# A change to a kernel

A Trainium2 kernel in raw Bass for eight cores. Each change is traced through the code before it is run; then its result is given, and at the end why.

## The inputs

From the reference program:

~~~python
kernel_name = 'mk_early_fusion_d2_tok_img768_r4_0912c6'
~~~

The reference program's inputs, by name, type and shape, before any split over the cores:

~~~text
x: float32 [32, 3, 64, 64]
txt: float32 [32, 77, 192]
L0_tok_W: float32 [192, 768]
L0_tok_b: float32 [192]
L0_attn_qkv_weight: float32 [576, 192]
L0_attn_qkv_bias: float32 [576]
L0_attn_proj_weight: float32 [192, 192]
L0_attn_proj_bias: float32 [192]
L0_ffn_gate_w: float32 [8, 192]
L0_ffn_shared_gate: float32 [2, 768, 192]
L0_ffn_shared_up: float32 [2, 768, 192]
L0_ffn_shared_down: float32 [2, 192, 768]
L0_ffn_routed_gate: float32 [8, 768, 192]
L0_ffn_routed_up: float32 [8, 768, 192]
L0_ffn_routed_down: float32 [8, 192, 768]
L1_attn_W_in: float32 [192, 1548]
L1_attn_conv_w: float32 [4, 1548]
L1_attn_theta_raw: float32 [1, 1, 12, 64, 1]
L1_attn_w_int_raw: float32 [1, 1, 6, 2, 64, 1]
L1_attn_decay_slopes: float32 [12]
L1_attn_score_scale: float32 [12]
L1_attn_score_bias: float32 [12]
L1_attn_phase_scale: float32 [12]
L1_attn_gated_norm_weight: float32 [1536]
L1_attn_W_readout: float32 [12, 128, 384]
L1_attn_W_gate: float32 [192, 1536]
L1_attn_W_out: float32 [2304, 192]
L1_ffn_ln1_g: float32 [192]
L1_ffn_ln1_b: float32 [192]
L1_ffn_qkv_w: float32 [576, 192]
L1_ffn_proj_w: float32 [192, 192]
L1_ffn_proj_b: float32 [192]
L1_ffn_ln2_g: float32 [192]
L1_ffn_ln2_b: float32 [192]
L1_ffn_gate_w: float32 [8, 192]
L1_ffn_gate_b: float32 [8]
L1_ffn_w1: float32 [8, 768, 192]
L1_ffn_b1: float32 [8, 768]
L1_ffn_w2: float32 [8, 192, 768]
L1_ffn_b2: float32 [8, 192]
~~~

## The kernel

This version passes the check below. Parts that the changes do not touch are left out, as marked.

~~~python
from contextlib import ExitStack, contextmanager
import numpy as np
import concourse.bass as bass
from concourse import mybir
F32 = mybir.dt.float32
BF16 = mybir.dt.bfloat16
I32 = mybir.dt.int32
ALU = mybir.AluOpType
ACT = mybir.ActivationFunctionType
X = mybir.AxisListType.X
NCORES = 8
BALL, NP_, NTXT, D = 32, 16, 77, 192
B = BALL // NCORES
L = NP_ + NTXT
T = B * L
TP = 124
TPG = 3
SPG = 4
GT = TP * TPG
G = T // GT
NTILE = T // TP
D1 = D - 128
KP = 768
HEADS, HD = 12, 16
HID, NE = 768, 8
IC = HID // 128
assert GT == SPG * L and G * GT == T and G == 1
class Core:
    def __init__(self, nc, ctx):
# ... lines 30 to 33 left out
        self.x0 = self.sb(ctx, "x0", [128, T])
        self.x1 = self.sb(ctx, "x1", [128, T])
# ... lines 36 to 42 left out
        self.kbd = self.sb(ctx, "kbd", [128, HEADS // 4, SPG, 4, L])
        self.vo = self.sb(ctx, "vo", [L, SPG, HEADS, HD + 1])
        self.PS = ctx.enter_context(nc.psum_tensor("PS", [128, 8, 512], F32))
    def sb(self, ctx, name, shape, dt=F32):
        return ctx.enter_context(self.nc.sbuf_tensor(name, shape, dt))
    def keep_busy(self, pe, count, bank=7):
        unit = self.ident[:, :].bitcast(BF16)
        for _ in range(count):
            pe.matmul(self.PS[:, bank, 0:256], unit[:, 0:128], unit[:, :], start=True, stop=True)
# ... lines 52 to 75 left out
def embed(k, a, loads, mw, aw):
    nc = k.nc
    KC = KP // 128
    with k.phase() as ctx:
# ... lines 80 to 114 left out
        n_text = len([1 for q in range(B) for _ in rows_of(q * L + NP_, NTXT)])
# ... lines 116 to 121 left out
        with nc.Block() as block:
            @block.sync
            def _(sp):
                txt = a["txt"].rearrange("b l d -> (b l) d").rearrange("(p t) d -> p t d", t=NTT)
                def text(g):
                    at = slice(edges[g], edges[g + 1])
# ... lines 128 to 136 left out
                for q in range(B):
                    for row, p, t, n in rows_of(q * L + NP_, NTXT):
# ... lines 139 to 143 left out
                for q in range(B):
                    for row, p, t, n in rows_of(q * L, NP_):
# ... lines 146 to 148 left out
            def _(po):
                po.memset(k.kbd[:, :, :, :, :], 0.0)
                for u in range(SPG):
                    po.memset(k.vo[:, u, :, HD:HD + 1], 1.0)
            @block.vector
            def _(v):
# ... lines 155 to 157 left out
                v.memset(k.x1[D1:128, :], 0.0).then_inc(consts, 1)
                v.wait_ge(consts, 4)
                v.memset(k.x1[D1:D1 + 1, :], 1.0)
# ... lines 161 to 181 left out
                def largest(g):
# ... lines 183 to 186 left out
                    while hi - lo > 1:
                        h = (hi - lo) // 2
                        top = size_of(g, slice(hi - h, hi))
                        ins = v.tensor_tensor(top, top, size_of(g, slice(lo, lo + h)), ALU.max)
# ... lines 191 to 197 left out
                def largest_weight(c, n):
                    v.wait_ge(weight_in[c], 16)
                    v.tensor_reduce(k.wmax[0:n, c:c + 1], (aw.w0, aw.w1)[c][0:n, :], X, ALU.max, apply_absolute_value=True)
# ... lines 201 to 227 left out
            def _(pe):
# ... lines 229 to 242 left out
                turn(0, tok[0:TTP, NTT - 1, :], TTP, slice(0, TTP))
# ... lines 244 to 248 left out
                turn(1, mag[:, NPT - 1, :], 128, slice(TTP, TTP + 128)).then_inc(turned, 1)
                k.keep_busy(pe, 14, 0)
            @block.scalar
            def _(act):
# ... lines 253 to 258 left out
                def sizes(g):
                    lo, hi, p = groups[g]
                    act.wait_ge(rs_ready[g], 1)
                    for x in range(lo, hi):
                        at = x - lo if g == IMAGE else x
                        act.activation(size_of(g, slice(at, at + 1))[:, 0, :], tok[0:p, x, :], ACT.Abs,
                                       scale=rs[0:p, x:x + 1], bias=nb[0:p, x:x + 1]).then_inc(normed[g], 1)
# ... lines 266 to 270 left out
                for m in range(NPT):
                    act.wait_ge(mm, m + 1)
                    act.activation(tok[:, NTT + m, :], k.PS[:, m, 0:D], ACT.Copy).then_inc(ev, 1)
# ... lines 274 to 277 left out
                act.activation(k.x0[:, :], k.PS[:, 6, 0:GT], ACT.Copy)
                act.activation(k.x1[0:D1, :], k.PS[0:D1, 7, 0:GT], ACT.Copy)
                act.preload_act_table_set("natural_log_exp_and_others")
class Spread:
# ... lines 282 to 284 left out
    def sums(self, v, src, t):
        return v.bn_stats(self.st[:, t * 6:(t + 1) * 6], src[:, t * D:(t + 1) * D])
# ... lines 287 to 297 left out
class Norm:
    def __init__(self, k, ctx, tag, src, xt, keep=None, gain=None, spread=None, column=None, again=False):
        self.k, self.src, self.xt, self.keep, self.gain = k, src, xt, keep, gain
# ... lines 301 to 322 left out
    def vector(self, v, wait=None):
        mv, src = self.mv, self.src
        if not self.known:
            for t in range(NTILE):
                if wait is not None:
                    v.wait_ge(wait, t + 1)
                self.spread.sums(v, src, t).then_inc(self.stats, 1)
# ... lines 330 to 335 left out
        for t in range(NTILE):
            dst = self.xt[:, t, :] if self.keep is None else self.keep[:, t * D:(t + 1) * D]
            v.tensor_scalar(dst, src[:, t * D:(t + 1) * D], mv[:, t * 2:t * 2 + 1],
# ... lines 339 to 348 left out
    def root(self, act):
# ... lines 350 to 352 left out
        if self.again:
            act.activation(self.sd[:, :], var, ACT.Sqrt, scale=1.0 + 1e-5, bias=self.k.eps10[0:TP, :]).then_inc(self.sd_ready, 1)
            return
        act.activation(self.sd[:, :], var, ACT.Sqrt, bias=self.k.eps5[0:TP, :]).then_inc(self.sd_ready, 1)
    def rows_a(self, act):
# ... lines 358 to 361 left out
        if self.gain:
            act.activation(k.x0[:, :], k.PS[:, 0, 0:GT], ACT.Identity, scale=gb[:, 0:1], bias=gb[:, 1:2]).then_inc(self.x0_ready, 1)
        else:
            act.activation(k.x0[:, :], k.PS[:, 0, 0:GT], ACT.Copy).then_inc(self.x0_ready, 1)
    def rows_b(self, v):
# ... lines 367 to 370 left out
        if self.gain:
            v.tensor_scalar(k.x1[0:D1, :], k.PS[0:D1, 1, 0:GT], gb[0:D1, 2:3], gb[0:D1, 3:4], ALU.mult, ALU.add).then_inc(self.x1_ready, 1)
        else:
            v.tensor_copy(k.x1[0:D1, :], k.PS[0:D1, 1, 0:GT]).then_inc(self.x1_ready, 1)
# ... lines 375 to 377 left out
class AttentionWeights:
    def __init__(self, k, ctx, tag, w, proj, home=None):
        cols = w.shape[1]
        if home is None:
            home = [k.sb(ctx, tag + n, [128, cols + D]) for n in ("wp0", "wp1")]
        self.w0, self.p0 = home[0][:, 0:cols], home[0][:, cols:cols + D]
        self.w1, self.p1 = home[1][:, 0:cols], home[1][:, cols:cols + D]
        self.loads = [(self.w0[:, :], w[0:128, :]), (self.w1[:, :], w[128:256, :]), (self.p0[:, :], proj[0:128, :]),
                      (self.p1[:, :], proj[128:256, :])]
        self.w_in = nc_sem(k, tag + "w_in")
    def load(self, sp):
        for dst, src in self.loads:
            sp.dma_start(dst, src).then_inc(self.w_in, 16)
def attention(k, tag, resid, aw, spread, smooth=False, sync_work=None, pool_work=None, twice=None, twice_column=None):
# ... lines 392 to 406 stand in the diff
        rz = k.sb(ctx, tag + "rz", [L, 2, HEADS])
        o = k.sb(ctx, tag + "o", [L, 2, HEADS, HD])
        oT0 = k.sb(ctx, tag + "oT0", [128, GT])
        oT1 = k.sb(ctx, tag + "oT1", [128, GT])
        sm = k.sb(ctx, tag + "sm", [128, 16])
        outer = inner = None
        if twice:
            rows = qT[0:TP, 0:2, :].rearrange("p a n -> p (a n)")[:, 0:NTILE * D].rearrange("p (t d) -> p t d", d=D)
# ... lines 415 to 430 stand in the diff
            return k.PS[0:L, OB[u // 2], (u % 2) * D:(u % 2 + 1) * D]
        def result_of(u):
            return k.PS[0:L, OB[u % 2], 0:HEADS * VA]
        with nc.Block() as block:
            @block.sync
            def _(sp):
                if inner:
                    inner.load(sp)
                if sync_work:
                    sync_work(sp)
            @block.gpsimd
            def _(po):
                po.memset(oT1[D1:128, :], 0.0).then_inc(s["rows_set"], 1)
                po.wait_ge(s["rows_set"], 1)
                po.memset(oT1[D1:D1 + 1, :], 1.0).then_inc(s["ones_set"], 1)
                po.wait_ge(s["ones_set"], 1)
                if pool_work:
                    if smooth:
                        po.wait_ge(s["smoothed"], 4)
                    pool_work(po)
            @block.vector
            def _(v):
                if inner:
                    inner.vector(v)
# ... lines 455 to 457 left out
                if smooth:
# ... lines 459 to 469 left out
                    for c, n in enumerate((128, D1)):
                        v.tensor_scalar(sm[0:n, 12 + c:13 + c].bitcast(I32), sm[0:n, 10 + c:11 + c].bitcast(I32),
                                        -8388608, None, ALU.bitwise_and).then_inc(s["smooth_cs"], 1)
                    v.wait_ge(s["smooth_cs"], 4)
                    for c, n in enumerate((128, D1)):
                        v.reciprocal(sm[0:n, 14 + c:15 + c], sm[0:n, 12 + c:13 + c]).then_inc(s["smooth_inv"], 1)
                    v.wait_ge(s["smooth_inv"], 2)
                    for part in (slice(0, EARLY), slice(EARLY, WC)):
                        for c, (ww, n) in enumerate(((w0, 128), (w1, D1))):
# ... lines 479 to 489 stand in the diff
                    v.wait_ge(s["s_mm"], n + 1)
                    v.tensor_reduce(mx[:, h, :], scores_of(n), X, ALU.max).then_inc(s["mx_ready"], 1)
                    v.wait_ge(s["mx_ready"], n + 1)
                    after(v, "p_turned", n - RING + 1)
                    v.tensor_tensor(P[:, h, :, :], scores_of(n), mx[:, h, :].unsqueeze(2).to_broadcast([L, 4, L]),
                                    ALU.subtract).then_inc(s["s_free"], 1)
                def keep_v(u):
                    v.wait_ge(s["v_mm"], 2 * (u // 2 + 1))
                    v.tensor_copy(vo[:, u, :, 0:HD], values_of(u).rearrange("p (h d) -> p h d", d=HD)).then_inc(s["v_ev"], 1)
                def normalise(u):
                    h = u % 2
                    v.wait_ge(s["o_mm"], NC * (u + 1))
                    oo = result_of(u).rearrange("p (h d) -> p h d", d=VA)
                    v.reciprocal(rz[:, h, :], oo[:, :, HD]).then_inc(s["rz_ready"], 1)
                    v.wait_ge(s["rz_ready"], u + 1)
                    after(v, "o_turned", u - 1)
                    v.tensor_tensor(o[:, h, :, :], oo[:, :, 0:HD], rz[:, h, :].unsqueeze(2).to_broadcast([L, HEADS, HD]),
                                    ALU.mult).then_inc(s["o_ready"], 1)
                for c in range(NC):
                    keep_k(c)
                for u in range(SPG):
                    keep_v(u)
                for n in range(NU):
                    shift(n)
                    if n >= 5 and n % NC == 2:
                        normalise(n // NC - 1)
                normalise(SPG - 1)
                if outer:
                    v.wait_ge(outer.xt_ready, NTILE)
                for j in range(TPG):
                    v.wait_ge(s["y_mm"], j + 1)
                    r = resid[:, j * D:(j + 1) * D]
                    v.tensor_tensor(r, k.PS[0:TP, SB[j], 0:D], r, ALU.add).then_inc(s["y_added"], 1)
# ... lines 523 to 527 left out
            def _(act):
# ... lines 529 to 532 left out
                if smooth:
                    for c, n in enumerate((128, D1)):
                        for q, src in ((0, k.gmax), (2, k.wmax)):
                            act.activation(sm[0:n, 4 + q + c:5 + q + c], src[0:n, c:c + 1], ACT.Ln).then_inc(s["smooth_ln"], 1)
                    act.wait_ge(s["smooth_sum"], 4)
                    for c, n in enumerate((128, D1)):
                        act.activation(sm[0:n, 10 + c:11 + c], sm[0:n, 8 + c:9 + c], ACT.Exp).then_inc(s["smooth_exp"], 1)
                    act.wait_ge(s["smooth_inv"], 2)
                    for c, (xx, n) in enumerate(((k.x0, 128), (k.x1, D1))):
                        act.activation(xx[0:n, :], xx[0:n, :], ACT.Copy, scale=sm[0:n, 14 + c:15 + c]).then_inc(s["x_smoothed"], 1)
                ready(act)
# ... lines 544 to 557 stand in the diff
                    p = P[:, n % RING, :, :]
                    act.activation(p, p, ACT.Exp, scale=float(HD) ** -0.5).then_inc(s["p_ready"], 1)
                def turned_p(n):
                    act.wait_ge(s["p_turned"], n + 1)
                    after(act, "o_mm", n - RING + 1)
                    act.activation(PT[:, n % RING, :, :], k.PS[0:L, TB[n % 2], 0:4 * L].rearrange("p (j l) -> p j l", j=4),
                                   ACT.Copy).then_inc(s["pt_ready"], 1)
                def turned_out(u):
# ... lines 566 to 574 stand in the diff
                        turned_p(n - 1)
                    if n >= 7 and n % NC == 1:
                        turned_out(n // NC - 2)
                turned_p(NU - 1)
                turned_out(SPG - 2)
                turned_out(SPG - 1)
                act.preload_act_table(ACT.Sqrt)
            @block.tensor
            def _(pe):
                if inner:
                    k.keep_busy(pe, 10)
                    inner.tensor(pe)
                else:
                    k.keep_busy(pe, 26)
                ready(pe)
# ... lines 590 to 600 stand in the diff
                    pe.matmul(values_of(u), k.x1[:, t], w1[:, WQK:WC], start=False, stop=True).then_inc(s["v_mm"], 1)
# ... lines 602 to 619 stand in the diff
                def weigh(n):
                    u, c = divmod(n, NC)
                    pe.wait_ge(s["v_ev"], SPG)
                    pe.wait_ge(s["pt_ready"], n + 1)
                    after(pe, "o_ready", u - 1)
                    for j in range(4):
                        hd = 4 * c + j
                        ins = pe.matmul(result_of(u)[:, hd * VA:(hd + 1) * VA], PT[:, n % RING, j, :], vo[:, u, hd, :],
                                        start=True, stop=True)
                    ins.then_inc(s["o_mm"], 1)
                def turn_o(u):
                    pe.wait_ge(s["o_ready"], u + 1)
                    after(pe, "ot_ready", u)
# ... lines 633 to 643 stand in the diff
                    scores(n)
                for n in range(NU):
                    if n + 3 < NU:
                        scores(n + 3)
                    turn(n)
                    if n >= 1:
                        weigh(n - 1)
                    if n >= 6 and n % NC == 0:
                        turn_o(n // NC - 2)
                def project(j):
                    pe.wait_ge(s["ot_ready"], ((j + 1) * TP - 1) // L + 1)
                    t = slice(j * TP, (j + 1) * TP)
                    y = k.PS[0:TP, SB[j], 0:D]
# ... lines 657 to 660 left out
                turn_o(SPG - 2)
                pe.wait_ge(s["ones_set"], 1)
                project(0)
                turn_o(SPG - 1)
                project(1)
                project(2)
                k.keep_busy(pe, 10, TB[0])
SLOTS = 3
class ExpertBuffers:
    def __init__(self, k, ctx, tag, up, down, n_up, gate, gate_b=None):
        self.up, self.down, self.n_up = up, down, n_up
        self.xh = k.sb(ctx, tag + "xh", [128, T], BF16)
        self.xl = k.sb(ctx, tag + "xl", [128, T], BF16)
        self.xr = k.sb(ctx, tag + "xr", [128, T], BF16)
# ... lines 675 to 694 left out
    def load(self, sp, e):
        h = e % SLOTS
        for dst, src in ((self.f0[:, h, :], self.up[e, 0:128, :]),
# ... lines 698 to 701 left out
            sp.dma_start(dst, src).then_inc(self.w_in[h], 16)
    def high(self, full, h, cols):
        return full[:, h, cols].bitcast(BF16)[:, 1::2]
    def low(self, po, e):
        h = e % SLOTS
        every = slice(0, self.n_up)
# ... lines 708 to 710 left out
        po.tensor_tensor(self.dl[:, h, :], self.fd[:, h, :], self.high(self.fd, h, slice(0, IC * D)), ALU.subtract).then_inc(self.down_low, 1)
def nc_sem(k, name):
    return k.nc.alloc_semaphore(name)
class Router:
    def __init__(self, k, ctx, tag, cw, on_softmax, eb, norm, b2=None, n_cols=NE):
# ... lines 716 to 744 left out
    def logits(self, pe):
        k, eb = self.k, self.eb
        pe.wait_ge(eb.gate_in, 16 * eb.n_gate)
        for t in range(NTILE):
            y = k.PS[0:TP, self.BANK, t * NE:(t + 1) * NE]
            c = slice(t * TP, (t + 1) * TP)
            pe.matmul(y, k.x0[:, c], eb.g0[:, :], start=True, stop=False)
            ins = pe.matmul(y, k.x1[0:D1, c], eb.g1[:, :], start=False, stop=True)
# ... lines 753 to 764 left out
    def scalar(self, act):
        k, eb = self.k, self.eb
        act.activation(eb.xh[:, :], k.x0[:, :], ACT.Copy).then_inc(self.x_high, 1)
        act.wait_ge(self.norm.x1_ready, 1)
        act.activation(eb.xr[0:D1, :], k.x1[0:D1, :], ACT.Copy).then_inc(self.x_high, 1)
        act.wait_ge(self.l_mm, 1)
        act.activation(self.lg[:, :, :], k.PS[0:TP, self.BANK, 0:NTILE * NE].rearrange("p (t e) -> p t e", e=NE),
                       ACT.Copy).then_inc(self.l_ready, 1)
        act.wait_ge(self.shifted, 1)
        act.activation(self.pr[:, :, :], self.pr[:, :, :], ACT.Exp).then_inc(self.exp_ready, 1)
    def turned_weights(self, act):
        act.wait_ge(self.cw_turned, 1)
        act.activation(self.cwT[:, :], self.k.PS[0:NTILE * NE, self.BANK, 0:TP], ACT.Copy).then_inc(self.cwT_ready, 1)
# ... lines 778 to 781 left out
    def shift(self, v):
# ... lines 783 to 793 left out
        v.tensor_tensor(eb.xr[D1:2 * D1, :], k.x1[0:D1, :], eb.xr[0:D1, :], ALU.subtract).then_inc(self.x_low, 1)
# ... lines 795 to 806 left out
    def best(self, v, n):
        cand, oh = self.cand, (self.oh1, self.oh2)[n]
        src = self.pr if self.on_softmax else self.lg
        if n == 1:
            self.after(v, v.scalar_tensor_tensor(self.key[:, :, :], self.oh1[:, :, :], -1e30, src[:, :, :], ALU.mult, ALU.add))
            src = self.key
        self.after(v, v.tensor_reduce(self.r1[:, 3, :], src[:, :, :], X, ALU.max))
        self.after(v, v.tensor_tensor(cand[:, :, :], src[:, :, :], self.over(3), ALU.is_equal))
# ... lines 815 to 832 left out
def experts(k, tag, cw, n_exp, eb, gated, on_softmax, src, spread, out=None, gain=None, add_in=False, b1=None, b2=None, sync_more=None,
# ... lines 834 to 838 left out
    NCW = cw.shape[1] // NTILE
# ... lines 840 to 847 left out
    with k.phase(last=out is not None) as ctx:
# ... lines 849 to 853 left out
        norm = Norm(k, ctx, tag + "n_", src, sg[0:TP, :, :].rearrange("p a n -> p (a n)")[:, 0:NTILE * D].rearrange("p (t d) -> p t d", d=D),
# ... lines 855 to 870 left out
        with nc.Block() as block:
# ... lines 872 to 888 left out
            def _(po):
                if add_in:
                    po.tensor_tensor(k.H[:, :], k.H[:, :], src[:, :], ALU.add).then_inc(added, 1)
# ... lines 892 to 896 left out
            def _(pe):
                def first(e, c):
# ... lines 899 to 910 left out
                    for q in range(NQ):
                        w = slice(q * HID + c * 128, q * HID + (c + 1) * 128)
# ... lines 913 to 920 left out
                def second(e, c):
# ... lines 922 to 926 left out
                    w = slice(c * D, (c + 1) * D)
                    dh = eb.high(fd, h, w)
                    for j in range(TPG):
# ... lines 930 to 932 left out
                        t = slice(j * TP, (j + 1) * TP)
# ... lines 934 to 958 left out
            def _(act):
# ... lines 960 to 967 left out
                for e in range(n_exp):
                    for c in range(IC):
# ... lines 970 to 981 left out
                        act.activation(hi[:, c % NB, :], up_bank(n), ACT.Copy).then_inc(hi_ready, 1)
# ... lines 983 to 1042 left out
NWI = NZ - 1 + SPG
KV_AT = (1, 2, 3, 4, 5, 6)
Q_AT = ((7, 8), (9, 10), (11, 12))
assert len(KV_AT) == NKC == 6 and len(Q_AT) == NQC and NZ == 13
def heads_of(c):
    return 4 * (c // 2) + c % 2, 4 * (c // 2) + 2 + c % 2
class MixerWeights:
    def __init__(self, k, ctx, tag, a):
        sb = lambda n, shape: k.sb(ctx, tag + n, shape)
        self.wi0 = sb("wi0", [128, NWI * 128])
        self.wi1 = sb("wi1", [128, NWI * 128])
        self.wg0 = sb("wg0", [128, KH * 128])
        self.wg1 = sb("wg1", [128, KH * 128])
# ... lines 1056 to 1064 stand in the diff
        self.mean = sb("mean", [128, 1])
        self.sel_dram = a["c_sel"]
        self.small_loads = [(self.small[:, 0:NS + 3 * NKC], a["mm_small"])]
        self.readout_loads = [(self.nw[:, :], a["mm_nw"]), (self.wr[:, :, :, :], a["mm_wr"])]
        self.out_loads = [(self.wo[:, :, :], a["mm_wo"])]
        self.in_loads = [(self.wi0[:, :], a["mm_wi"][0:128, :]), (self.wi1[:, :], a["mm_wi"][128:256, :])]
        self.gate_loads = [(self.cwt[:, :, :], a["mm_cw"]),
                           (self.wg0[:, :], a["mm_wg"][0:128, :]), (self.wg1[:, :], a["mm_wg"][128:256, :])]
        self.loads = self.out_loads + self.in_loads + self.gate_loads
        self.w_in = nc_sem(k, tag + "w_in")
        self.small_in = nc_sem(k, tag + "small_in")
        self.readout_in = nc_sem(k, tag + "readout_in")
    def load_small(self, sp):
        for dst, src in self.small_loads:
            sp.dma_start(dst, src).then_inc(self.small_in, 16)
    def load_part(self, sp, part):
        for dst, src in (self.readout_loads, self.out_loads, self.in_loads, self.gate_loads)[part]:
            sp.dma_start(dst, src).then_inc(self.readout_in if part == 0 else self.w_in, 16)
    def scale(self, po):
# ... lines 1084 to 1091 left out
def mixer_setup(k, ctx, mw):
    par, hp, tw = mw.par, mw.hp, mw.tw
    s = {n: k.sem(ctx, "mm_" + n) for n in ("par_a", "par_v", "th_v", "tw_a", "par_ready", "tw_ready")}
    def scalar(act):
        act.preload_act_table_set("natural_log_exp_and_others")
        act.wait_ge(mw.small_in, 16 * len(mw.small_loads))
        act.activation(par[:, TH, :], par[:, TH, :], ACT.Exp, scale=-1.0).then_inc(s["par_a"], 1)
        act.activation(par[:, PSA, :], par[:, PSC, :], ACT.Abs).then_inc(s["par_a"], 1)
        act.activation(par[:, STH, :], par[:, PSC, :], ACT.Sign).then_inc(s["par_a"], 1)
        act.activation(hp[:, 3:4], hp[:, 2:3], ACT.Abs).then_inc(s["tw_a"], 1)
        act.activation(par[:, WINT, :], par[:, WINT, :], ACT.Exp).then_inc(s["par_a"], 1)
        act.wait_ge(s["tw_a"], 1)
        act.activation(hp[:, 4:5], hp[:, 3:4], ACT.Exp, scale=-1.0).then_inc(s["tw_a"], 1)
        act.wait_ge(s["tw_a"], 2)
        act.activation(hp[:, 5:6], hp[:, 4:5], ACT.Ln, bias=1.0).then_inc(s["par_a"], 1)
        act.wait_ge(s["tw_ready"], 1)
        act.activation(tw[:, :], tw[:, :], ACT.Exp, scale=hp[:, 7:8]).then_inc(s["tw_a"], 1)
        act.wait_ge(s["par_ready"], 2)
    def vector(v):
# ... lines 1111 to 1113 left out
        v.tensor_scalar(par[:, TH, :], par[:, TH, :], 1.0, None, ALU.add).then_inc(s["th_v"], 1)
        v.wait_ge(s["th_v"], 1)
        v.reciprocal(par[:, TH, :], par[:, TH, :]).then_inc(s["th_v"], 1)
        v.wait_ge(s["th_v"], 2)
        v.tensor_scalar(par[:, TH, :], par[:, TH, :], 2.999, 0.001, ALU.mult, ALU.add).then_inc(s["par_v"], 1)
        v.tensor_scalar(par[:, TMP, :], par[:, WINT, :], 1e-6, None, ALU.add).then_inc(s["par_v"], 1)
        v.scalar_tensor_tensor(hp[:, 6:7], hp[:, 2:3], 0.0, hp[:, 5:6], ALU.max, ALU.add).then_inc(s["par_v"], 1)
        v.wait_ge(s["par_v"], 3)
        v.reciprocal(par[:, TMP, :], par[:, TMP, :]).then_inc(s["par_v"], 1)
        v.tensor_scalar(hp[:, 7:8], hp[:, 6:7], -1.0, None, ALU.mult).then_inc(s["tw_ready"], 1)
        v.wait_ge(s["par_v"], 4)
        v.scalar_tensor_tensor(par[:, WINT, :], par[:, WINT, :], float(HH) ** -0.5, par[:, TMP, :], ALU.mult, ALU.mult).then_inc(s["par_v"], 1)
        v.scalar_tensor_tensor(par[:, NSTH, :], par[:, TH, :], -1.0, par[:, STH, :], ALU.mult, ALU.mult).then_inc(s["par_v"], 1)
        v.tensor_scalar(par[:, CBIAS, :], par[:, TH, :], -1.0, float(np.pi / 2), ALU.mult, ALU.add).then_inc(s["par_ready"], 1)
        v.wait_ge(s["par_v"], 6)
        v.tensor_scalar(par[:, STH, :], par[:, NSTH, :], -1.0, None, ALU.mult).then_inc(s["par_ready"], 1)
        v.tensor_scalar(par[:, TMP, :], par[:, PSA, :], -1.0, None, ALU.mult)
    return scalar, vector
def memory_mixer(k, tag, mw, spread, sync_work):
# ... lines 1133 to 1135 left out
    with k.phase() as ctx:
        wi0, wi1, wg0, wg1, wr, wo, cwt = mw.wi0, mw.wi1, mw.wg0, mw.wg1, mw.wr, mw.wo, mw.cwt
        par, hp, tw, ones, mean = mw.par, mw.hp, mw.tw, mw.ones, mw.mean
        sb = lambda n, *shape: k.sb(ctx, tag + n, [128, *shape])
        sel = sb("sel", NKC, SPG, 128)
# ... lines 1141 to 1151 left out
        z0, st, sa, pw, pd, iv = (sb(n, L) for n in ("z0", "st", "sa", "pw", "pd", "iv"))
        wk = sb("wk", 2, L)
# ... lines 1154 to 1157 left out
        gt = k.kbd[:, :, :, :, :].rearrange("p c s j l -> p (c s j l)").rearrange("p (c i n) -> p c i n", c=NKC, i=2)
# ... lines 1159 to 1172 left out
        EARLY = 4
        WB, RT, RO, SS, RB, OB = 2, 3, (0, 4), 7, 2, (6, 3)
        out_tile = lambda j: k.PS[0:TP, OB[j // 2], (j % 2) * D:(j % 2 + 1) * D]
        conv_out = lambda m: k.PS[:, CB[PLACE[m]], 0:(L if m == 0 else GT)]
# ... lines 1177 to 1191 left out
        with nc.Block() as block:
# ... lines 1193 to 1198 left out
            def _(pe):
# ... lines 1200 to 1202 left out
                def conv(m):
# ... lines 1204 to 1206 left out
                    if m == 0:
                        for q in range(SPG):
                            wc, t = slice(q * 128, (q + 1) * 128), slice(q * L, (q + 1) * L)
                            pe.matmul(conv_out(0), wi0[:, wc], k.x0[:, t], start=(q == 0), stop=False)
                            ins = pe.matmul(conv_out(0), wi1[:, wc], k.x1[:, t], start=False, stop=(q == SPG - 1))
                        ins.then_inc(s["z_mm"], 1)
                        return
                    wc = slice((m + SPG - 1) * 128, (m + SPG) * 128)
                    pe.matmul(conv_out(m), wi0[:, wc], k.x0[:, :], start=True, stop=False)
                    pe.matmul(conv_out(m), wi1[:, wc], k.x1[:, :], start=False, stop=True).then_inc(s["z_mm"], 1)
                def gate(g):
                    after(pe, "g_ready", GBPREV[g] + 1)
                    after(pe, "z_taken", GBTAKEN[g])
                    wc = slice(g * 128, (g + 1) * 128)
                    y = k.PS[:, GB[g], 0:GT]
                    pe.matmul(y, wg0[:, wc], k.x0[:, :], start=True, stop=False)
                    pe.matmul(y, wg1[:, wc], k.x1[:, :], start=False, stop=True).then_inc(s["g_mm"], 1)
                def spread(c, what):
# ... lines 1225 to 1231 left out
                    for q in range(SPG):
                        ins = pe.matmul(k.PS[:, (WB, RT)[what], q * L:(q + 1) * L], sel[:, c, q, :], wk[:, what, :], start=True, stop=True)
# ... lines 1234 to 1246 left out
                def readout(c, q):
# ... lines 1248 to 1254 left out
                    if q == 2:
                        for half in range(2):
                            at = slice(half * EX + 128, half * EX + EX)
                            for part in range(2):
                                for i in range(2):
                                    rows = slice(64 * i, 64 * i + 64)
                                    ins = pe.matmul(k.PS[rows, RO[n % 2] + half, 0:GT], wr[rows, c, part, at],
                                                    f[rows, c % 3, part, :], start=(part == 0), stop=(part == 1))
                                    if half == 1 and part == 1:
                                        ins.then_inc(s["ro_mm"], 1)
                        return
                    for part in range(2):
                        for i in range(2):
                            rows = slice(64 * i, 64 * i + 64)
                            ins = pe.matmul(k.PS[:, RO[n % 2] + i, 0:GT], wr[rows, c, part, q * EX:q * EX + 128],
                                            f[rows, c % 3, part, :], start=(part == 0), stop=(part == 1))
                            if part == 1:
                                ins.then_inc(s["ro_mm"], 1)
                def spread_scale():
                    pe.wait_ge(s["rs_ready"], 1)
                    for j in range(NTILE):
                        ins = pe.matmul(k.PS[:, RB, j * TP:(j + 1) * TP], rs[0:TP, j:j + 1].to_broadcast([TP, 128]),
                                        k.ident[0:TP, 0:TP], start=True, stop=True)
                    ins.then_inc(s["rsb_mm"], 1)
                def out_product(n, j):
# ... lines 1280 to 1283 left out
                    t = slice(j * TP, (j + 1) * TP)
# ... lines 1285 to 1339 left out
            def _(act):
# ... lines 1341 to 1344 left out
                def tap(m):
                    act.wait_ge(s["z_mm"], PLACE[m] + 1)
                    act.activation(zdst(m), conv_out(m), ACT.Copy, scale=cwt[:, m, KS - 1:KS]).then_inc(s["tap_a"], 1)
# ... lines 1348 to 1353 left out
                def softplus_start():
                    act.wait_ge(s["z0_ready"], 1)
                    act.activation(st[:, :], z0[:, :], ACT.Identity, scale=hp[:, 0:1], bias=hp[:, 1:2]).then_inc(s["sp_a"], 1)
                    act.wait_ge(s["sp_a"], 1)
                    act.activation(sa[:, :], st[:, :], ACT.Abs).then_inc(s["sp_a"], 1)
                def softplus_end():
                    act.wait_ge(s["sp_a"], 2)
                    act.activation(sa[:, :], sa[:, :], ACT.Exp, scale=-1.0).then_inc(s["sp_a"], 1)
# ... lines 1362 to 1366 left out
                def divide(c):
                    act.wait_ge(s["d_ready"], c + 1)
                    act.activation(r[:, c, :], dd[:, c, :], ACT.Ln, scale=-1.0).then_inc(s["r_a"], 1)
                    act.wait_ge(s["r_a"], c + 1)
                    act.activation(r[:, c, :], r[:, c, :], ACT.Exp, scale=-1.0).then_inc(s["r_ready"], 1)
                def trig(c):
                    if c < EARLY:
                        act.wait_ge(s["inv_ready"], c + 1)
                    else:
                        act.wait_ge(s["late_ready"], c - EARLY + 1)
                    after(act, "prod_ready", c - 1)
                    act.activation(cs[:, c % 2, 0, :], r[:, c, :], ACT.Sin, scale=par[:, TH, c:c + 1], bias=par[:, CBIAS, c:c + 1])
                    act.activation(cs[:, c % 2, 1, :], r[:, c, :], ACT.Sin, scale=par[:, NSTH, c:c + 1],
                                   bias=par[:, STH, c:c + 1]).then_inc(s["trig_ready"], 1)
# ... lines 1381 to 1388 left out
                def keep(c, q):
                    n = 3 * c + q
                    act.wait_ge(s["ro_mm"], 2 * n + 2)
                    if q < 2:
                        act.activation((zz, yg)[q][:, c, :, :], read_out(n), ACT.Copy).then_inc(s["kept"], 1)
                        return
                    act.activation(dr[:, c, :, :], read_out(n), ACT.Copy).then_inc(s["kept"], 1)
                def tanh(c):
                    act.wait_ge(s["gs_ready"], 2 * c + 1)
                    act.activation(yg[:, c, :, :], yg[:, c, :, :], ACT.Tanh, scale=0.5).then_inc(s["th_ready"], 1)
                    act.wait_ge(s["gs_ready"], 2 * c + 2)
                    act.activation(gr[:, c, :], gr[:, c, :], ACT.Tanh, scale=0.5).then_inc(s["th_ready"], 1)
# ... lines 1401 to 1473 left out
            def _(v):
# ... lines 1475 to 1479 left out
                def taps(m):
                    n = 1 if m == 0 else SPG
# ... lines 1482 to 1485 left out
                    for q in range(1, KS):
                        ins = v.scalar_tensor_tensor(zs[:, :, q:L], ps[:, :, 0:L - q], cwt[:, m, KS - 1 - q:KS - q], zs[:, :, q:L],
# ... lines 1488 to 1492 left out
                def weights():
# ... lines 1494 to 1496 left out
                    v.tensor_tensor(st[:, :], st[:, :], tw[:, :], ALU.mult).then_inc(s["sp_v"], 1)
# ... lines 1498 to 1508 left out
                    v.tensor_tensor(wk[:, 1, 1:L], pd[:, 0:L - 1], iv[:, 1:L], ALU.mult).then_inc(s["wk_ready"], 1)
                def weighted(c):
# ... lines 1511 to 1513 left out
                    v.scalar_tensor_tensor(zw[:, 0, :], zz[:, c, 0, :], par[:, WINT, c:c + 1], k.PS[:, WB, 0:GT],
                                           ALU.mult, ALU.mult).then_inc(s["zw_ready"], 1)
                def refine(c):
                    at = c - EARLY
# ... lines 1518 to 1550 left out
                def scaled_gate(c):
# ... lines 1552 to 1554 left out
                    rb = k.PS[:, RB, 0:GT].unsqueeze(1).to_broadcast([128, 2, GT])
                    v.tensor_tensor(yg[:, c, :, :], yg[:, c, :, :], rb, ALU.mult).then_inc(s["gs_ready"], 1)
                def scaled_rest(c):
                    v.wait_ge(s["kept"], 3 * c + 3)
                    v.tensor_tensor(gr[:, c, :], gr[:, c, :], k.PS[:, RB, 0:GT], ALU.mult).then_inc(s["gs_ready"], 1)
# ... lines 1560 to 1575 left out
                for c in range(NKC):
# ... lines 1577 to 1583 left out
                    if EARLY + c < NKC:
                        refine(EARLY + c)
# ... lines 1586 to 1606 left out
            def _(po):
                def divisor(c):
                    po.wait_ge(s["az_ready"], c + 1)
                    po.tensor_scalar(dd[:, c, :], dd[:, c, :], par[:, TMP, c:c + 1], -1.0, ALU.mult, ALU.add).then_inc(s["d_ready"], 1)
# ... lines 1611 to 1628 left out
                for c in range(EARLY):
# ... lines 1630 to 1633 left out
                po.memset(k.kbd[:, :, :, :, :], 0.0)
def program(nc, a, out):
    with ExitStack() as ctx:
# ... lines 1637 to 1639 left out
        with ExitStack() as part:
            eb = ExpertBuffers(k, part, "ex1_", a["ex1_up"], a["ex1_down"], 2 * HID, a["rt1_gate"])
            cw = k.sb(part, "cw1", [TP, NTILE * (NE + 2)])
            aw = AttentionWeights(k, part, "at1_", a["at1_w"], a["at1_proj"])
            def first_loads(sp):
                for dst, src in aw.loads[2:]:
                    sp.dma_start(dst, src).then_inc(aw.w_in, 16)
# ... lines 1647 to 1654 left out
            attention(k, "at1_", k.H, aw, spread, smooth=True, sync_work=expert_loads, pool_work=first_low)
            experts(k, "ex1_", cw, NE + 2, eb, True, True, k.H, spread, sync_more=mw.load_part, pool_more=mw.scale)
# ... lines 1657 to 1668 left out
            def second_loads(sp):
                eb.load_gate(sp)
                for e in range(SLOTS):
                    eb.load(sp, e)
            def second_low(po):
                for e in range(SLOTS):
                    eb.low(po, e)
            attention(k, "at2_", k.Zr, aw, spread, sync_work=second_loads, pool_work=second_low, twice=(a["ln1_g"], a["ln1_b"]), twice_column=inner_column)
            experts(k, "ex2_", cw, NE, eb, False, False, k.Zr, spread,
                    out=out.rearrange("b l d -> (b l) d").rearrange("(t p) d -> p t d", p=TP), gain=(a["ln2_g"], a["ln2_b"]), column=last_column, add_in=True, b1=a["ex2_b1"], b2=a["ex2_b2"])
# ... lines 1679 to 1690 stand in the diff
        if last is not None:
            rows[D] = last
        return rows
    a = {}
    a["patches"] = x["x"].reshape(BALL, 3, 4, 16, 4, 16).transpose(3, 5, 1, 0, 2, 4).reshape(KP, BALL * NP_)
    a["tokWT"] = x["L0_tok_W"].T
    a["tok_b"] = x["L0_tok_b"].reshape(1, D)
# ... lines 1698 to 1704 stand in the diff
    up = np.concatenate([x["L0_ffn_routed_up"], x["L0_ffn_shared_up"]])
    down = np.concatenate([x["L0_ffn_routed_down"], x["L0_ffn_shared_down"]])
    a["ex1_up"] = np.concatenate([gate, up], axis=1).transpose(0, 2, 1)
    a["ex1_down"] = down.transpose(0, 2, 1)
    pair = np.array([[heads_of(c)[i] * HH + f for i in range(2) for f in range(HH)] for c in range(NKC)])
    nk = KH * HH
    qcol = nk + KH + 2 * np.arange(KQ * HH).reshape(NQC, 128)
    def chunks(w):
        z = np.zeros(w.shape[:-1] + (NZ, 128), w.dtype)
        z[..., 0, 0:KH] = w[..., nk:nk + KH]
# ... lines 1715 to 1718 left out
    w = chunks(x["L1_attn_W_in"])
    each = np.zeros((D, SPG, SPG, 32), w.dtype)
    for q in range(SPG):
        each[:, q, q, 0:KH] = w[:, 0, 0:KH]
    a["mm_wi"] = full(np.concatenate([each.reshape(D, SPG * 128), w[:, 1:].reshape(D, (NZ - 1) * 128)], axis=1))
    w = chunks(x["L1_attn_conv_w"])
    w[:, 0] = np.tile(w[:, 0, 0:32], (1, SPG))
    a["mm_cw"] = w.transpose(2, 1, 0)
    ph = np.repeat(x["L1_attn_phase_scale"], HH)
    par = np.stack([x["L1_attn_theta_raw"].reshape(-1)[pair], x["L1_attn_w_int_raw"].reshape(-1)[pair],
# ... lines 1729 to 1736 stand in the diff
    a["mm_wg"] = full(x["L1_attn_W_gate"][:, by_part])
    w = x["L1_attn_W_readout"].reshape(KH * 2 * HH, 2 * EX)
    a["mm_wr"] = w[by_part].reshape(NKC, 2, 128, 2 * EX).transpose(2, 0, 1, 3)
    w = x["L1_attn_W_out"].reshape(KH, EX, D)
    by_chunk = w[[list(heads_of(c)) for c in range(NKC)]]
    rest = by_chunk[:, :, 128:].reshape(NKC, 1, 128, D)
    a["mm_wo"] = np.concatenate([by_chunk[:, :, :128], rest], axis=1).reshape(3 * NKC, 128, D).transpose(1, 0, 2)
    a["c_sel"] = np.zeros((128, NKC, SPG, 128), np.float32)
    for c in range(NKC):
        for i, h in enumerate(heads_of(c)):
            for q in range(SPG):
# ... lines 1748 to 1750 left out
    a["at2_w"] = full(qkv(x["L1_ffn_qkv_w"]))
    a["at2_proj"] = full(x["L1_ffn_proj_w"].T, x["L1_ffn_proj_b"])
    a["rt2_gate"], a["rt2_gate_b"] = x["L1_ffn_gate_w"].T, x["L1_ffn_gate_b"].reshape(1, NE)
    a["ex2_up"] = x["L1_ffn_w1"].transpose(0, 2, 1)
    a["ex2_b1"] = x["L1_ffn_b1"].reshape(NE * IC, 128).T
    a["ex2_down"] = x["L1_ffn_w2"].transpose(0, 2, 1)
    half = NTILE
    a["ex2_b2"] = np.zeros((half, NE, half, D), np.float32)
    for t in range(half):
        a["ex2_b2"][t, :, t] = x["L1_ffn_b2"]
    a["ex2_b2"] = a["ex2_b2"].reshape(half * NE, half, D)
    return {n: np.ascontiguousarray(v) for n, v in a.items()}
def build(nc, arrays):
    a = {n: nc.dram_tensor(n + "_dram", v.shape, F32, kind="ExternalInput").ap() for n, v in arrays.items()}
    out = nc.dram_tensor("out_dram", (B, L, D), F32, kind="ExternalOutput").ap()
    program(nc, a, out)
def kernel(**inputs):
    import concourse.bacc as bacc
    from concourse.bass_utils import run_bass_kernel_spmd
    shared = layout({n: np.asarray(v) for n, v in inputs.items()})
    patches, tok_w = shared.pop("patches"), shared.pop("tokWT").reshape(KP // 128, 128, D)
    per_core = []
    for core in range(NCORES):
        order = np.roll(np.arange(BALL), -core * B)
        mine = dict(shared)
        own = patches.reshape(KP, BALL, NP_)[:, order].reshape(KP // 128, 128, BALL * NP_)
        mine["emb"] = np.ascontiguousarray(np.concatenate([own, tok_w], axis=2).transpose(1, 0, 2))
        mine["txt"] = np.ascontiguousarray(shared["txt"][order])
# ... lines 1779 to 1782 left out
    return np.concatenate([r.results[core]["out_dram"] for core in range(NCORES)], axis=0)
~~~

## The check

Each version is built for the chip and then run in the instruction-level simulator with its race detector on. The run must end, and the outputs must be finite and agree with the reference within bounds. A version can fail by a data race, a semaphore race, a deadlock, NaN or inf, wrong values, a read of memory that it has not written, or a refusal by the build. The simulator fills memory that was never written with NaN and refuses most reads of bytes that still belong to an earlier tile.

## Change 1, to the kernel above

~~~diff
--- before.py
+++ after.py
@@ -392,15 +392,17 @@
     nc = k.nc
     NC = HEADS // 4
     NU = SPG * NC
-    WQK = 2 * NC * 128
+    WQK = 3 * 128
     WC = WQK + D
-    EARLY = (NC + 1) * 128
+    EARLY = 2 * 128
+    HALF = 64
+    ROWS = (slice(0, HALF), slice(HALF, 128), slice(0, HALF))
     VA = HD + 1
     RING = 4
     with k.phase() as ctx:
         w0, w1, p0, p1 = aw.w0, aw.w1, aw.p0, aw.p1
         kbd, vo = k.kbd, k.vo
-        qT = k.sb(ctx, tag + "qT", [128, NC, GT])
+        qT = k.sb(ctx, tag + "qT", [128, 2, GT])
         P = k.sb(ctx, tag + "P", [L, RING, 4, L])
         PT = k.sb(ctx, tag + "PT", [L, RING, 4, L])
         mx = k.sb(ctx, tag + "mx", [L, RING, 4])
@@ -415,16 +417,22 @@
             outer = Norm(k, ctx, tag + "no_", k.H, None, keep=resid, spread=spread)
             inner = Norm(k, ctx, tag + "ni_", k.H, rows, gain=twice, spread=spread, column=twice_column, again=True)
         names = ("smooth_ln", "smooth_sum", "smooth_exp", "smooth_cs", "smooth_inv", "smoothed", "x_smoothed",
-                 "q_mm", "k_mm", "q_ev", "k_ev_a", "k_ev_v", "v_mm", "v_ev", "s_mm", "mx_ready",
+                 "q_mm", "k_mm", "r_mm", "q_ev", "k_ev_a", "k_ev_v", "v_mm", "v_ev", "s_mm", "mx_ready",
                  "s_free", "p_ready", "p_turned", "pt_ready", "o_mm", "rz_ready", "o_ready", "o_turned", "ot_ready",
                  "y_mm", "y_added", "stats", "rows_set", "ones_set")
         s = {n: k.sem(ctx, tag + n) for n in names}
-        SB, KB, TB, TO, OB = (0, 1, 2), (3, 4, 5), (4, 5), 3, (6, 7)
+        SB, KB, RB, TB, TO, OB = (0, 1, 2), 3, 5, (4, 5), 3, (6, 7)
         def after(e, sem, count):
             if count > 0:
                 e.wait_ge(s[sem], count)
         def ready(e):
             e.wait_ge(aw.w_in, 16 * (2 if smooth else 4))
+        def keys_of(c):
+            rows, bank = (ROWS[c], KB) if c < 2 else (slice(HALF, 128), RB)
+            return k.PS[rows, bank, 0:GT].rearrange("p (s l) -> p s l", s=SPG)
+        def share_of(c, j):
+            rows = ROWS[c] if c < 2 else slice(HALF, 128)
+            return k.mask[rows, j:j + 1]
         def scores_of(n):
             return k.PS[0:L, SB[n % len(SB)], 0:4 * L].rearrange("p (j l) -> p j l", j=4)
         def values_of(u):
@@ -479,11 +487,9 @@
                             v.tensor_scalar(ww[0:n, part], ww[0:n, part], sm[0:n, 12 + c:13 + c], None, ALU.mult).then_inc(s["smoothed"], 1)
                 ready(v)
                 def keep_k(c):
-                    v.wait_ge(s["k_mm"], c + 1)
+                    v.wait_ge(s["k_mm" if c < 2 else "r_mm"], 1)
                     for j in (2, 3):
-                        r = slice(32 * j, 32 * j + 32)
-                        src = k.PS[r, KB[c], 0:GT].rearrange("p (s l) -> p s l", s=SPG)
-                        ins = v.tensor_copy(kbd[r, c, :, j, :], src)
+                        ins = v.tensor_scalar(kbd[ROWS[c], c, :, j, :], keys_of(c), share_of(c, j), None, ALU.mult)
                     ins.then_inc(s["k_ev_v"], 1)
                 def shift(n):
                     h = n % RING
@@ -544,14 +550,12 @@
                 if not smooth:
                     act.preload_act_table(ACT.Exp)
                 def keep_q(c):
-                    act.wait_ge(s["q_mm"], c + 1)
-                    act.activation(qT[:, c, :], k.PS[:, SB[c], 0:GT], ACT.Copy).then_inc(s["q_ev"], 1)
+                    act.wait_ge(s["q_mm" if c == 0 else "r_mm"], 1)
+                    act.activation(qT[:, c, :], k.PS[:, SB[0] if c == 0 else RB, 0:GT], ACT.Copy).then_inc(s["q_ev"], 1)
                 def keep_k(c):
-                    act.wait_ge(s["k_mm"], c + 1)
+                    act.wait_ge(s["k_mm" if c < 2 else "r_mm"], 1)
                     for j in (0, 1):
-                        r = slice(32 * j, 32 * j + 32)
-                        src = k.PS[r, KB[c], 0:GT].rearrange("p (s l) -> p s l", s=SPG)
-                        ins = act.activation(kbd[r, c, :, j, :], src, ACT.Copy)
+                        ins = act.activation(kbd[ROWS[c], c, :, j, :], keys_of(c), ACT.Copy, scale=share_of(c, j))
                     ins.then_inc(s["k_ev_a"], 1)
                 def exps(n):
                     act.wait_ge(s["s_free"], n + 1)
@@ -566,9 +570,11 @@
                     act.wait_ge(s["o_turned"], u + 1)
                     act.activation(oT0[:, u * L:(u + 1) * L], k.PS[:, TO, 0:L], ACT.Copy)
                     act.activation(oT1[0:D1, u * L:(u + 1) * L], k.PS[0:D1, TO, L:2 * L], ACT.Copy).then_inc(s["ot_ready"], 1)
-                for c in range(NC):
-                    keep_q(c)
-                    keep_k(c)
+                keep_q(0)
+                keep_k(0)
+                keep_k(1)
+                keep_q(1)
+                keep_k(2)
                 for n in range(NU):
                     exps(n)
                     if n >= 1:
@@ -590,11 +596,11 @@
                 if smooth:
                     pe.wait_ge(s["smoothed"], 2)
                     pe.wait_ge(s["x_smoothed"], 2)
-                def q_or_k(half, c):
-                    wc = slice((half * NC + c) * 128, (half * NC + c + 1) * 128)
-                    y = k.PS[:, (SB, KB)[half][c], 0:GT]
+                def block_of(b):
+                    wc = slice(b * 128, (b + 1) * 128)
+                    y = k.PS[:, (SB[0], KB, RB)[b], 0:GT]
                     pe.matmul(y, w0[:, wc], k.x0[:, :], start=True, stop=False)
-                    pe.matmul(y, w1[:, wc], k.x1[:, :], start=False, stop=True).then_inc(s[("q_mm", "k_mm")[half]], 1)
+                    pe.matmul(y, w1[:, wc], k.x1[:, :], start=False, stop=True).then_inc(s[("q_mm", "k_mm", "r_mm")[b]], 1)
                 def values(u):
                     t = slice(u * L, (u + 1) * L)
                     pe.matmul(values_of(u), k.x0[:, t], w0[:, WQK:WC], start=True, stop=False)
@@ -602,18 +608,15 @@
                 def scores(n):
                     u, c = divmod(n, NC)
                     if u == 0:
-                        pe.wait_ge(s["q_ev"], min(n + 1, NC))
+                        pe.wait_ge(s["q_ev"], c // 2 + 1)
                         pe.wait_ge(s["k_ev_a"], c + 1)
                         pe.wait_ge(s["k_ev_v"], c + 1)
                     after(pe, "s_free", n - len(SB) + 1)
-                    pe.matmul(k.PS[0:L, SB[n % len(SB)], 0:4 * L], qT[:, c, u * L:(u + 1) * L], kbd[:, c, u, :, :],
+                    pe.matmul(k.PS[0:L, SB[n % len(SB)], 0:4 * L], qT[:, c // 2, u * L:(u + 1) * L], kbd[:, c, u, :, :],
                               start=True, stop=True).then_inc(s["s_mm"], 1)
                 def turn(n):
                     after(pe, "pt_ready", n - 1)
                     pe.wait_ge(s["p_ready"], n + 1)
-                    if n < 2:
-                        pe.wait_ge(s["k_ev_a"], n + 2)
-                        pe.wait_ge(s["k_ev_v"], n + 2)
                     for j in range(4):
                         ins = pe.transpose(k.PS[0:L, TB[n % 2], j * L:(j + 1) * L], P[:, n % RING, j, :], k.ident[0:L, 0:L])
                     ins.then_inc(s["p_turned"], 1)
@@ -633,11 +636,11 @@
                     oc = o[:, u % 2, :, :].rearrange("p h d -> p (h d)")
                     pe.transpose(k.PS[:, TO, 0:L], oc[:, 0:128], k.ident[0:L, 0:L])
                     pe.transpose(k.PS[0:D1, TO, L:2 * L], oc[:, 128:D], k.ident[0:L, 0:L]).then_inc(s["o_turned"], 1)
-                for c in range(NC):
-                    q_or_k(0, c)
-                    if smooth and c == 1:
-                        pe.wait_ge(s["smoothed"], 4)
-                    q_or_k(1, c)
+                block_of(0)
+                block_of(1)
+                if smooth:
+                    pe.wait_ge(s["smoothed"], 4)
+                block_of(2)
                 for u in range(SPG):
                     values(u)
                 for n in range(NC):
@@ -1056,9 +1059,9 @@
         self.wr = sb("wr", [128, NKC, 2, 2 * EX])
         self.wo = sb("wo", [128, 3 * NKC, D])
         self.cwt = sb("cwt", [128, NZ, KS])
-        NS = 8 + L
+        NS = 12 + L
         self.small = sb("small", [128, NS + 8 * NKC])
-        self.hp, self.tw = self.small[:, 0:8], self.small[:, 8:NS]
+        self.hp, self.tw, k.mask = self.small[:, 0:8], self.small[:, 12:NS], self.small[:, 8:12]
         self.par = self.small[:, NS:NS + 8 * NKC].rearrange("p (i c) -> p i c", c=NKC)
         self.nw = sb("nw", [128, KH])
         self.ones = sb("ones", [128, L])
@@ -1679,12 +1682,8 @@
 def layout(x):
     def col(v, n=1):
         return v.reshape(-1, n)
-    def heads32(w):
-        p = np.zeros((HEADS, 32) + w.shape[1:], w.dtype)
-        p[:, 0:HD] = w.reshape((HEADS, HD) + w.shape[1:])
-        return p.reshape((HEADS * 32,) + w.shape[1:])
     def qkv(w):
-        return np.concatenate([heads32(w[0:D]), heads32(w[D:2 * D]), w[2 * D:3 * D]], axis=0).T
+        return np.concatenate([w[0:128], w[D:D + 128], w[128:D], w[D + 128:2 * D], w[2 * D:3 * D]], axis=0).T
     def full(w, last=None):
         rows = np.zeros((256,) + w.shape[1:], w.dtype)
         rows[0:D] = w
@@ -1698,7 +1697,7 @@
     a["txt"] = x["txt"]
     a["c_ident"] = np.eye(128, dtype=np.float32)
     b = x["L0_attn_qkv_bias"]
-    a["at1_w"] = full(qkv(x["L0_attn_qkv_weight"]), np.concatenate([heads32(b[0:D]), heads32(b[D:2 * D]), b[2 * D:]]))
+    a["at1_w"] = full(qkv(x["L0_attn_qkv_weight"]), qkv(b))
     a["at1_proj"] = full(x["L0_attn_proj_weight"].T, x["L0_attn_proj_bias"])
     a["rt1_gate"] = x["L0_ffn_gate_w"].T
     gate = np.concatenate([x["L0_ffn_routed_gate"], x["L0_ffn_shared_gate"]])
@@ -1729,8 +1728,9 @@
                             ph[pair]]).transpose(2, 0, 1).reshape(128, 3 * NKC)
     each = np.zeros((32, 8), np.float32)
     each[0:KH, 0:3] = np.stack([x["L1_attn_score_scale"], x["L1_attn_score_bias"], x["L1_attn_decay_slopes"]], axis=1)
+    mask = (np.arange(128)[:, None] // HD % 4 == np.arange(4)[None, :]).astype(np.float32)
     dist = np.tile((MAXLEN - 1 - np.arange(L)).astype(np.float32), (128, 1))
-    a["mm_small"] = np.concatenate([np.tile(each, (SPG, 1)), dist, par], axis=1)
+    a["mm_small"] = np.concatenate([np.tile(each, (SPG, 1)), mask, dist, par], axis=1)
     by_part = np.array([[[h * 2 * HH + part * HH + f for h in heads_of(c) for f in range(HH)] for part in range(2)]
                         for c in range(NKC)]).reshape(-1)
     a["mm_nw"] = x["L1_attn_gated_norm_weight"].reshape(-1)[by_part].reshape(KH, 128).T
~~~

### Trace

1. Hunks in order.
 - Constants: `WQK` 768 to 384, `EARLY` 512 to 256; new `HALF`, `ROWS`; `qT` goes from 3 to 2 chunks.
 - Names and banks: new semaphore `r_mm`; `KB` becomes bank 3, `RB` bank 5; `keys_of` and `share_of` added.
 - Vector `keep_k`: two `tensor_scalar` over 64 rows with a mask column.
 - Scalar `keep_q`/`keep_k`: same rows, `scale=` mask column; new call order.
 - Tensor: `q_or_k` becomes `block_of`, banks 0, 3, 5; the `q_ev` count and `qT` index use `c // 2`; two waits leave `turn`; the prologue has three blocks.
 - `MixerWeights`: `NS` grows by 4; `k.mask` is columns 8 to 11 of `small`.
 - `layout`: `heads32` removed, `qkv` reordered, bias passed through `qkv`, mask built and put in `mm_small`.

2. Column layout. `qkv` concatenates Q heads 0-7 (128), K heads 0-7 (128), Q heads 8-11 (64), K heads 8-11 (64) and V (192), 576 in all. `WC = 384 + 192 = 576`, so values read columns 384:576, which is V. For the bias, `qkv(b)` works on a vector: the concatenation gives 576 and `.T` changes nothing. `AttentionWeights` takes `cols = w.shape[1]` = 576, so its tile shrinks. The layout agrees.

3. Does the mask pick the right head? Row r belongs to column j when `r // 16 % 4 == j`. Chunk 0 uses rows 0:64 of bank 3, head j at rows 16j. Chunk 1 uses rows 64:128, where r//16 runs 4 to 7 and gives j = 0 to 3, heads 4-7. Chunk 2 reads rows 64:128 of bank 5 (K heads 8-11) and writes `kbd[0:64, 2]`. `qT[:, 1]` holds Q heads 8-11 in rows 0:64, so the rows meet. Its rows 64:128 hold K values, which must meet zeros in `kbd[64:128, 2]`.

4. Are those rows zero? In the embedding, `po.memset(k.kbd[:, :, :, :, :], 0.0)` clears everything; the first attention writes only `ROWS[c]` in each chunk. The mixer uses `kbd` as `gt`, and a Pool `memset` of all of it stands last in its block. Both attentions therefore meet zeros outside the written halves.

5. Is the mask written before its first read? `small_loads` fills `small[:, 0:NS + 3 * NKC]`, 105 + 18 = 123 columns. The host array has 8 + 4 + 93 + 18 = 123. `tw` moves to 12:105, under `dist`; `par` starts at 105; `hp` still covers 0:8. `mixer_setup` has Scalar wait on `small_in`, and `embed` receives `mw`. The call and the allocation scope lie in lines left out, so they supply no finding. No printed write touches columns 8:12 after the load.

6. Operands. `scale=share_of(c, j)` and the Vector scalar are [64, 1] SBUF columns, one value per partition, starting at the same partition as the PSUM input. That fits ScalarE's and VectorE's pointer scalars in the Trainium skill. For chunk 2 the output starts at partition 0 and the input at 64. The printed Router instruction `v.tensor_tensor(eb.xr[D1:2 * D1, :], k.x1[0:D1, :], ...)` also moves 64 partitions on Vector; no printed line shows the move on Scalar, and the Trainium skill does not forbid it. GpSimd takes no part.

7. Smoothing. The loop writes columns 0:256 for both row groups (`smoothed` = 2), then 256:576 (`smoothed` = 4). Tensor waits 2 for blocks 0 and 1, which end at column 256, and 4 before block 2. Values follow that wait. The counts meet.

8. Semaphores and cycles. `q_mm`, `k_mm` and `r_mm` reach 1 each. Scalar runs `keep_q(0)`, `keep_k(0)`, `keep_k(1)`, `keep_q(1)`, `keep_k(2)`: `q_ev` reaches 2 and `k_ev_a` 3. Vector gives `k_ev_v` 3. `scores(0)` and `scores(1)` wait `q_ev` 1; `scores(2)` waits 2. No block of Tensor waits on an evacuation before issuing all three, so there is no cycle.

9. Do the waits removed from `turn` leave bank 5 exposed? `turn(1)` writes `TB[1]` = 5, which `keep_q(1)` and both engines' `keep_k(2)` read. Before any `turn`, Tensor issues `for n in range(NC): scores(n)`, and `scores(2)` waits `q_ev` 2, `k_ev_a` 3 and `k_ev_v` 3. Those counts cover every reader. The same waits precede `turn_o` into bank 3. `scores(0)` into bank 0 waits for `keep_q(0)`. Middle and last scores, n = 5 and n = 11, wait `s_free` as before.

10. `qT` as scratch in the second attention: `qT[0:TP, 0:2, :]` gives 744 floats and 576 are taken. Two chunks are enough.

11. Do the two evacuating engines still keep apart in PSUM? Before the change, Scalar read `r = slice(32 * j, 32 * j + 32)` for j = 0, 1, quadrants 0 and 1, and Vector j = 2, 3, quadrants 2 and 3. They shared a bank but no quadrant. Now both read `keys_of(c)`, whose rows do not depend on j:
 - chunk 0: both read rows 0:64 of bank 3;
 - chunk 1: both read rows 64:128 of bank 3;
 - chunk 2: both read rows 64:128 of bank 5.

12. Does a wait order them? Vector: `v.wait_ge(s["k_mm" if c < 2 else "r_mm"], 1)`, then j = 2 and 3. Scalar: `act.wait_ge(s["k_mm" if c < 2 else "r_mm"], 1)`, then j = 0 and 1. Neither waits on the other's `k_ev_a` or `k_ev_v`; only Tensor does. When `k_mm` becomes 1, both may start chunk 0. Scalar has `keep_q(0)` ahead, but that needs only `q_mm`, raised two matmuls earlier. Each instruction streams 372 elements per partition, so overlap is readily reached. Chunk 2 adds `keep_q(1)`, a Scalar read of all four quadrants of bank 5 that may run beside Vector's `keep_k(2)`.

13. Is read against read harmless? The destinations are disjoint, j 0, 1 against j 2, 3, so no SBUF bytes are contested. PSUM differs: the Trainium skill's page on PSUM says ScalarE and VectorE in one bank and quadrant at once raise `PSUM_COLLISION`, reads against reads included, and that colliding readers mostly get wrong data. It asks for a guard by bank and quadrant. The old quadrant split supplied that separation; the new rows do not, and no semaphore replaces it.

14. Weighing. Layout, mask, zeros, counts and removed waits close. The fault left is the unordered sharing of bank 3, rows 0:64, at `keep_k(0)`, repeated for chunks 1 and 2. It precedes any score, so it ranks first. The arithmetic itself is right, so a check that counted only byte overlaps involving a write would let it through; that is the doubt. The forecast is a PSUM bank conflict between the Scalar and Vector `keep_k`.

Verdict before the run: it fails with a data race (chance of passing: 41 in 100).

### Result

The version failed with a data race.

~~~text
PsumBankConflict: PSUM bank conflict (core 0): Activation READ(PS) and the earlier DVE READ(PS) both use PSUM bank 3, partitions 0-31, and nothing orders them: the earlier instruction is DVE instruction #126 and engine Activation is only synchronized with DVE instructions through #122.
Prior Instruction I-551 : DVE TensorScalarPtr out=[dt.float32@kbd_set+279:[[4464, 64], [372, 4], [1, 93]]] in=[dt.float32@PS_set+1536:[[4096, 64], [1, 372]], dt.float32@mm_small_set+11:[[153, 64], [1, 1]]] op0=AluOpType.mult reverse0=False op1=AluOpType.bypass reverse1=False apply_transpose=False is_tensor_scalar_addr=False is_scalar_tensor_tensor=False is_tensor_tensor_scan=False negate_second_output=False  update:S[at1_k_ev_v]++1
Current Instruction I-674 : ACT Activation wait:S[at1_k_mm]>=1 out=[dt.float32@kbd_set:[[4464, 64], [372, 4], [1, 93]]] in=[dt.float32@PS_set+1536:[[4096, 64], [1, 372]], 0, dt.float32@mm_small_set+8:[[153, 64], [1, 1]], 0] func=ActivationFunctionType.Copy 
~~~

## Trying a fix

Steps 11 and 12 found it: Scalar I-674 (mask column 8, j = 0) meets Vector I-551 (column 11, j = 3) in bank 3. Scalar must wait on `k_ev_v` per chunk; `keep_q(1)`, sharing bank 5, needs count 3. Vector's `keep_k` waits for no Scalar `keep_q` or `keep_k`, so no cycle arises.

~~~diff
--- before.py
+++ after.py
@@ -552,7 +552,9 @@
                 def keep_q(c):
                     act.wait_ge(s["q_mm" if c == 0 else "r_mm"], 1)
+                    after(act, "k_ev_v", NC * c)
                     act.activation(qT[:, c, :], k.PS[:, SB[0] if c == 0 else RB, 0:GT], ACT.Copy).then_inc(s["q_ev"], 1)
                 def keep_k(c):
                     act.wait_ge(s["k_mm" if c < 2 else "r_mm"], 1)
+                    act.wait_ge(s["k_ev_v"], c + 1)
                     for j in (0, 1):
                         ins = act.activation(kbd[ROWS[c], c, :, j, :], keys_of(c), ACT.Copy, scale=share_of(c, j))
~~~

Scalar now enters each shared half bank after Vector's last copy of that chunk, and `keep_q(1)` follows all three. Scalar on chunk 0 beside Vector on chunk 1 uses other quadrants. Vector raises `k_ev_v` to 3 from matmuls alone, so no deadlock follows. The remaining risk is a hidden fault in the second attention, chiefly whether `k.mask` stays allocated there, which rests on left-out lines. A pass is more likely than not. Chance of passing: 84 in 100.

The patched version passed the check.

The pass covers both attentions, so the forecast's worry over left-out lines about `k.mask` did not come true; the patched version was not run on a chip. The patch cures the fault and keeps the change, giving up Scalar's overlap with Vector on the same chunk. "Scalar must wait" is too strong: Vector could wait instead. "from matmuls alone" omits that in the first attention they need Scalar's earlier `x_smoothed`.

## Why change 1 failed

The Trainium skill's page on PSUM decides it: ScalarE and VectorE may not be in one bank and 32-partition quadrant at once, reads included. In the passing kernel `r = slice(32 * j, 32 * j + 32)` gave Scalar quadrants 0 and 1 and Vector 2 and 3. After the change both read `keys_of(c)`, whose rows do not depend on j, and neither engine waits for the other. The chip is exposed wherever the two reads overlap in time, and colliding readers mostly get wrong data.

The trace in hindsight. The forecast of failure was right, and steps 11 to 13 decided it.

Recounted: 384 + 192 = 576, 105 + 18 = 123, and `q_ev` reaches 2.

The result settles step 14's doubt that a check of byte overlaps might let it through. Step 12's chunk 2 overlap, with `keep_q(1)` beside Vector's `keep_k(2)`, has the same form, but the failing run stopped earlier; the patched version orders it, and no run tested it alone. Step 6's partition move on Scalar, from 64 to 0, stays in the patched version and passed the check. Step 5 left open the call and the allocation scope, which lie in left-out lines; the pass shows no fault there in the simulator.

To carry over. When a change widens the PSUM rows that Scalar and Vector evacuate from one bank, check per bank and 32-partition quadrant that one engine owns it or a semaphore orders the two, even when both only read.
